# A change to a kernel

A Trainium2 kernel in raw Bass. Each change is traced through the code before it is run; then its result is given, and at the end why.

## The inputs

From the reference program:

~~~python
kernel_name = 'mk_gps_d2_gnn_r16_e8c618'
~~~

The reference program's inputs, by name, type and shape:

~~~text
x: float32 [3125, 256]
src: int32 [100000]
dst: int32 [100000]
edge_type_64: int32 [100000]
edge_weight: float32 [100000]
edge_weight_n2: float32 [100000]
L0_gnn_query_emb: float32 [256]
L0_gnn_Wq: float32 [256, 256]
L0_gnn_bq: float32 [256]
L0_gnn_Wk: float32 [256, 256]
L0_gnn_bk: float32 [256]
L0_gnn_Wv: float32 [256, 256]
L0_gnn_bv: float32 [256]
L0_gnn_rel_w: float32 [64, 64]
L0_gnn_Wo: float32 [256, 256]
L0_gnn_bo: float32 [256]
L0_gnn_gamma: float32 [256]
L0_gnn_beta: float32 [256]
L0_mix_Wq: float32 [4, 256, 256]
L0_mix_Wk: float32 [4, 256, 256]
L0_mix_Wv: float32 [4, 256, 256]
L0_mix_Wo: float32 [4, 256, 256]
L0_mix_bo: float32 [4, 256]
L0_mix_ln1_g: float32 [4, 256]
L0_mix_ln1_b: float32 [4, 256]
L0_mix_W1: float32 [4, 256, 1024]
L0_mix_b1: float32 [4, 1024]
L0_mix_W2: float32 [4, 1024, 256]
L0_mix_b2: float32 [4, 256]
L0_mix_ln2_g: float32 [4, 256]
L0_mix_ln2_b: float32 [4, 256]
L0_ffn_gate_w: float32 [256, 16]
L0_ffn_gate_b: float32 [16]
L0_ffn_w1: float32 [16, 256, 512]
L0_ffn_w2: float32 [16, 256, 512]
L0_ffn_w3: float32 [16, 512, 256]
L1_gnn_gamma: float32 [256]
L1_gnn_beta: float32 [256]
L1_gnn_W_in: float32 [256, 256]
L1_gnn_b_in: float32 [256]
L1_gnn_W_out: float32 [256, 256]
L1_gnn_b_out: float32 [256]
L1_gnn_W_x2i: float32 [512, 512]
L1_gnn_b_x2i: float32 [512]
L1_gnn_W_h2h: float32 [256, 512]
L1_mix_Wqkv: float32 [1536, 256]
L1_mix_Wout: float32 [256, 512]
L1_mix_bout: float32 [256]
L1_ffn_attention_mask: float32 [8, 1, 1, 256]
L1_ffn_wr: float32 [256, 1]
L1_ffn_br: float32 [1]
L1_ffn_w1: float32 [256, 1024]
L1_ffn_b1: float32 [1024]
L1_ffn_w2: float32 [1024, 256]
L1_ffn_b2: float32 [256]
~~~

## The kernel

This version passes the check below. Parts that the changes do not touch are left out, as marked.

~~~python
import struct
import concourse.bass as bass
from concourse import mybir
from contextlib import ExitStack
F32 = mybir.dt.float32
BF16 = mybir.dt.bfloat16
I32 = mybir.dt.int32
ALU = mybir.AluOpType
ACT = mybir.ActivationFunctionType
AX = mybir.AxisListType
ds = bass.ds
N = 3125
D = 256
P = 128
NT = -(-N // P)
TAIL = N - (NT - 1) * P
NU = 4
E = 100000
EP = 125
EC = E // EP
# ... lines 21 to 30 left out
FILL = 16
# ... lines 32 to 38 left out
NP = NT * P
# ... lines 40 to 44 left out
NX, HX, PICK = 16, 512, 2
XT = (PICK * N + NX * (P - 1)) // P
# ... lines 47 to 62 left out
class LinAtt:
# ... lines 64 to 68 left out
        sb = lambda name, shape, dt=F32: k.sb(c, "l_" + name, shape, dt)
# ... lines 70 to 73 left out
        self.Wq, self.WoT, self.M = (spare[:, j * LC * D:(j + 1) * LC * D].rearrange("p (c n) -> p c n", c=LC) for j in range(3))
# ... lines 75 to 105 left out
    def on_dve(self, dve, T, q, u):
        LH, heads = self.LH, self.heads
        wide = lambda x: x.unsqueeze(2).to_broadcast([P, LH, self.LD])
        K, V, va = self.KV[:, 0, :], self.KV[:, 1, :], self.va
# ... lines 110 to 165 left out
    def finish_dve(self, dve):
        chunks = lambda x: x.rearrange("p (c n) -> p c n", c=2)
        dve.wait_ge(self.s_bd, 1)
        dve.tensor_tensor(self.CD[:, :, :], self.DOT[:, :].rearrange("p (c n) -> p c n", c=self.LC),
                          self.bd[:, :].unsqueeze(1).to_broadcast([P, self.LC, P]), ALU.mult).then_inc(self.s_cd, 1)
# ... lines 171 to 176 left out
        dve.tensor_scalar(self.M2[:, :, :], chunks(self.pt[:, :]), 1.0 / N, None, ALU.mult)
# ... lines 178 to 193 left out
class Kernel:
    def __init__(self, nc, a):
        self.nc, self.a = nc, a
        self.ctx = ExitStack()
        self.sems, self.live = None, []
    def sb(self, ctx, name, shape, dt=F32):
        return ctx.enter_context(self.nc.sbuf_tensor(name, shape, dt))
    def pb(self, ctx, name, shape, dt=F32):
        return ctx.enter_context(self.nc.psum_tensor(name, shape, dt))
    def sem(self, name):
        s = self.sems.enter_context(self.nc.semaphore(name))
        self.live.append(s)
        return s
    def soft_sems(self, name, n):
        return [self.ctx.enter_context(self.nc.semaphore(f"{name}{i}")) for i in range(n)]
    def stage(self, build, *args):
        with ExitStack() as self.sems:
            self.live = []
            build(*args)
            with self.nc.Block() as block:
                @block.gpsimd
                def _(pool):
                    for s in self.live:
                        pool.sem_clear(s)
    def dram(self, name, shape, dt=F32):
        return self.nc.dram_tensor(name, shape, dt, kind="Internal").ap()
    def constants(self):
        nc, c = self.nc, self.ctx
        self.identf = identf = self.sb(c, "identf", [P, P])
        self.identb = identb = self.sb(c, "identb", [P, P], BF16)
        self.ones = ones = self.sb(c, "ones", [P, P])
        self.lower = lower = self.sb(c, "lower", [P, P])
        self.iota_t = iota_t = self.sb(c, "iota_t", [P, P])
        self.eps = eps = self.sb(c, "eps", [P, 1])
        self.zeros = self.sb(c, "zeros", [P, P])
        scratch = ExitStack()
        iota_i = self.sb(scratch, "iota_i", [P, P], I32)
        c_set, c_io = self.sem("c_set"), self.sem("c_io")
        with scratch, nc.Block() as block:
            @block.gpsimd
            def _(pool):
                pool.iota(iota_i[:, :], pattern=[[1, P]], base=0, channel_multiplier=0).then_inc(c_io, 1)
                pool.memset(identf[:, :], 0.0)
                pool.memset(ones[:, :], 1.0)
                pool.memset(eps[:, :], EPS)
                pool.drain()
                pool.affine_select(out=identf[:, :], in_=identf[:, :], compare_op=ALU.not_equal, fill=1.0,
                                   base=0, pattern=[[-1, P]], channel_multiplier=1).then_inc(c_set, 1)
                pool.affine_select(out=lower[:, :], in_=ones[:, :], compare_op=ALU.is_gt, fill=0.0,
                                   base=0, pattern=[[1, P]], channel_multiplier=-1)
            @block.vector
            def _(dve):
                dve.wait_ge(c_io, 1)
                dve.tensor_copy(iota_t[:, :], iota_i[:, :])
                dve.wait_ge(c_set, 1)
                dve.tensor_copy(identb[:, :], identf[:, :])
                dve.memset(self.zeros[:, :], 0.0)
    def finish_stats(self, dve, st, mean, var, n):
        dve.tensor_tensor(mean, st[:, 0:n, 1], st[:, 0:n, 4], ALU.subtract)
        dve.tensor_tensor(var, st[:, 0:n, 2], st[:, 0:n, 5], ALU.add)
        dve.drain()
        dve.tensor_tensor(mean, mean, mean, ALU.mult)
        dve.tensor_scalar(var, var, 1.0 / D, None, ALU.mult)
        dve.drain()
        dve.scalar_tensor_tensor(out=var, in0=mean, scalar=0.25, in1=var, op0=ALU.mult, op1=ALU.add)
        dve.drain()
        dve.tensor_tensor(mean, st[:, 0:n, 1], st[:, 0:n, 4], ALU.add)
        dve.drain()
        return dve.tensor_scalar(mean, mean, 0.5, None, ALU.mult)
    def split3(self, dve, parts, x, rest):
        dve.tensor_copy(parts[0], x)
        dve.drain()
        dve.tensor_tensor(rest, x, parts[0], ALU.subtract)
        dve.drain()
        dve.tensor_copy(parts[1], rest)
        dve.drain()
        dve.tensor_tensor(parts[2], rest, parts[1], ALU.subtract)
    def open_up(self):
        nc, a, XN, RES = self.nc, self.a, self.XN, self.RES
        n = self.sem
        x_in, x_st, x_sd, x_xn, x_set, z_tail = (n(f"x_{x}") for x in ("in", "st", "sd", "xn", "set", "z"))
        s_in, s_pin, s_io, s_cp, s_ior = (n(f"q_{x}") for x in ("in", "pin", "io", "cp", "ior"))
        s_oh, s_hs, s_cnt, s_hd = (n(f"q_{x}") for x in ("oh", "hs", "cnt", "hd"))
        s_p0, s_w1, s_p1 = (n(f"q_{x}") for x in ("p0", "w1", "p1"))
        s_cf, s_ct, s_cr, s_cd, s_park, s_rec = (n(f"q_{x}") for x in ("cf", "ct", "cr", "cd", "park", "rec"))
        HC, HL, HH = 50, 64, N // 64 + 1
        NB = EC // HC
        K, SG, SP = self.KEYS, self.SG, self.SP
        with ExitStack() as c:
            sb = lambda name, shape, dt=F32: self.sb(c, "q_" + name, shape, dt)
            X, st = sb("x", [P, NT, D]), sb("stats", [P, NT, 6])
            mean, var, rstd, sq = sb("mean", [P, NT]), sb("var", [P, NT]), sb("rstd", [P, NT]), sb("sq", [P, NT])
            WT, WR = sb("wt", [EP, 2, EC]), sb("wr", [EP, 2, EC])
            CF, CROW = self.CELL, sb("crow", [P, 2, 4 * P])
            DI, SI, TI = sb("di", [P, SW], I32), sb("si", [P, SW], I32), sb("ti", [P, SW], I32)
            SGI = sb("sgi", [P, LOW], I32)
            FARI, CPI = sb("fari", [EP, EC], I32), sb("cpi", [EP, 2], I32)
# ... lines 291 to 297 stand in the diff
            pp = self.pb(c, "q_pp", [P, SW])
            ph, pm = self.pb(c, "q_ph", [P, 512]), self.pb(c, "q_pm", [P, 512])
            parts = [self.REC[:, :, 0:6].rearrange("p e (w j) -> p w e j", j=3)[:, :, :, j] for j in range(3)]
            with nc.Block() as block:
                @block.sync
                def _(sp):
                    sp.wait_ge(z_tail, 1)
                    sp.dma_start(X[:, 0:NT - 1, :], a["x"][0:(NT - 1) * P, :].rearrange("(t p) d -> p t d", p=P)).then_inc(x_in, 16)
                    sp.dma_start(X[0:TAIL, NT - 1, :], a["x"][(NT - 1) * P:N, :]).then_inc(x_in, 16)
                    sp.wait_ge(x_set, 1)
                    self.fill(sp, 0, EARLY)
                    sp.wait_ge(s_cd, 16 * -(-EC // P))
                    sp.wait_ge(s_park, 16)
                @block.gpsimd
                def _(pool):
                    pool.iota(SGI[:, :], pattern=[[0, LOW]], base=0, channel_multiplier=1).then_inc(s_io, 1)
                    pool.iota(FARI[:, :], pattern=[[1, EC]], base=CELLS, channel_multiplier=EC).then_inc(s_io, 1)
                    pool.iota(NKI[:, :], pattern=[[P, NT]], base=0, channel_multiplier=1).then_inc(s_io, 1)
                    pool.iota(PI[:, :], pattern=[[0, 1]], base=0, channel_multiplier=1).then_inc(s_io, 1)
                    pool.iota(CPI[:, :], pattern=[[1, 2]], base=249, channel_multiplier=-2).then_inc(s_io, 1)
                    v = self.bd[:, :].rearrange("p (h d) -> p h d", d=32)
                    pool.affine_select(out=v, in_=self.ones[:, :].rearrange("p (h d) -> p h d", d=32), compare_op=ALU.is_ge, fill=0.0,
                                       base=0, pattern=[[-32, P // 32], [0, 32]], channel_multiplier=1)
                    pool.drain()
# ... lines 322 to 330 stand in the diff
                    dve.memset(self.ZERO[:, :], 0.0).then_inc(x_set, 1)
                    dve.memset(self.blk[:, :], 0)
                    dve.memset(K[:, 0, :], FAR)
                    dve.memset(self.rst[:, :, :], 0.0)
                    dve.wait_ge(s_io, 5)
                    dve.tensor_scalar(CPI[:, :], CPI[:, :], 23, None, ALU.logical_shift_left)
                    for j in range(LOW):
                        dve.tensor_scalar(SGI[:, j:j + 1], SGI[:, j:j + 1], j, 1, ALU.arith_shift_right, ALU.bitwise_and)
                    dve.tensor_copy(self.FARF[:, :], FARI[:, :])
                    dve.drain()
                    dve.tensor_scalar(self.C2[:, :], CPI[:, 0:1].bitcast(F32), 1.5, None, ALU.mult).then_inc(s_cp, 1)
                    dve.tensor_scalar(SG[:, :], SGI[:, :], -2.0, 1.0, ALU.mult, ALU.add)
                    dve.tensor_copy(self.pcol[:, :], PI[:, :])
                    dve.tensor_scalar(NKI[:, :], NKI[:, :], 18, BARE, ALU.logical_shift_left, ALU.bitwise_or)
                    dve.drain()
                    dve.tensor_tensor(SP[:, 1:], SG[:, 0:LOW - 1], SG[:, 1:], ALU.mult)
                    dve.wait_ge(s_in, 48)
                    live = lambda x: x[0:EP, 0:EC]
                    dve.scalar_tensor_tensor(out=CF[:, :], in0=live(SI), scalar=float(NP), in1=live(DI), op0=ALU.mult, op1=ALU.add).then_inc(s_cf, 1)
                    dve.tensor_scalar(live(YI), live(DI), HL - 1, None, ALU.bitwise_and)
                    dve.drain()
                    dve.tensor_copy(dp[:, :], live(YI))
                    dve.drain()
                    dve.tensor_scalar(live(YI), live(DI), 6, None, ALU.arith_shift_right)
                    dve.drain()
                    dve.tensor_copy(dt[:, :], live(YI))
                    dve.drain()
                    dve.wait_ge(s_ior, 1)
                    for b in range(NB):
                        need(dve, s_hs, b - 1)
# ... lines 361 to 373 stand in the diff
                            dve.tensor_tensor(sq[:, :], rstd[:, :], rstd[:, :], ALU.mult)
                            dve.drain()
                            dve.scalar_tensor_tensor(out=self.rst[:, :, 2], in0=var[:, :], scalar=float(D), in1=sq[:, :], op0=ALU.mult, op1=ALU.mult)
# ... lines 377 to 386 stand in the diff
                    dve.tensor_scalar(live(DI), live(DI), 18, 1 << 30, ALU.logical_shift_left, ALU.bitwise_or)
# ... lines 388 to 394 stand in the diff
                    dve.tensor_tensor(K[0:EP, 0, 0:EC].bitcast(I32), live(DI), live(TI), ALU.bitwise_or)
                    dve.wait_ge(s_hd, 1)
                    dve.tensor_copy(AI[:, :], pm[:, 0:NT])
                    dve.tensor_scalar(EF[:, :], pm[:, 0:NT], 0.5, float(ROW), ALU.is_lt, ALU.mult)
                    dve.drain()
                    dve.tensor_scalar(AI[:, :], AI[:, :], ROW - 1, None, ALU.bitwise_and)
                    dve.tensor_scalar(EF[:, NT - 1:], EF[:, NT - 1:], self.lower[:, TAIL:TAIL + 1], None, ALU.mult)
                    dve.drain()
                    dve.tensor_scalar(AF[:, :], AI[:, :], -1.0, float(ROW), ALU.mult, ALU.add)
                    dve.drain()
                    dve.tensor_copy(AI[:, :], AF[:, :])
                    dve.drain()
                    dve.tensor_scalar(AI[:, :], AI[:, :], ROW - 1, None, ALU.bitwise_and)
                    dve.drain()
                    dve.tensor_tensor(AF[:, :], AI[:, :], EF[:, :], ALU.add)
                    dve.drain()
                    dve.tensor_tensor(MN[:, :, :], self.iota_t[:, 0:ROW].unsqueeze(1).to_broadcast([P, NT, ROW]), AF[:, :].unsqueeze(2).to_broadcast([P, NT, ROW]), ALU.is_lt)
                    more = K[:, 0, EC:EC + NT * ROW].rearrange("p (t j) -> p t j", j=ROW)
                    dve.drain()
                    dve.copy_predicated(more, MN[:, :, :], NKI[:, :].bitcast(F32).unsqueeze(2).to_broadcast([P, NT, ROW]))
                    dve.drain()
                @block.scalar
                def _(act):
                    for dst, x in ((DI, "dst"), (SI, "src"), (TI, "edge_type_64")):
                        act.dma_start(dst[0:EP, 0:EC], a[x].rearrange("(p e) -> p e", p=EP)).then_inc(s_in, 16)
                    for w, x in enumerate(("edge_weight", "edge_weight_n2")):
                        act.dma_start(WT[:, w, :], a[x].rearrange("(p e) -> p e", p=EP)).then_inc(s_pin, 16)
                    act.activation(ior[:, :, :], self.iota_t[0:EP, 0:HL].unsqueeze(2).to_broadcast([EP, HL, HC]), ACT.Copy).then_inc(s_ior, 1)
                    act.wait_ge(s_cp, 1)
                    act.activation(self.REC[:, :, 6:7], CPI[:, 0:1].bitcast(F32).unsqueeze(1).to_broadcast([EP, EC, 1]), ACT.Copy)
                    self.load_front(act, 0)
                    self.load_back(act, 0)
                    act.wait_ge(s_pin, 32)
                    act.activation(parts[0], WT[:, :, :], ACT.Copy).then_inc(s_p0, 1)
                    for h in range(2):
                        act.wait_ge(s_ct, h + 1)
                        whole = min(4, EC // P - 4 * h)
                        cells = lambda x: x.rearrange("p (q n) -> p q n", n=P)[:, 0:whole, 0:EP]
                        last = act.activation(cells(CROW[:, h, :]), cells(pp[:, h * 512:h * 512 + 512]), ACT.Copy)
                        if whole < 4:
                            rest = slice(whole * P, whole * P + EP)
                            last = act.activation(CROW[0:EC % P, h, rest], pp[0:EC % P, h * 512:h * 512 + 512][:, rest], ACT.Copy)
                        last.then_inc(s_cr, 1)
                        act.wait_ge(s_cr, h + 1)
                        for q in range(4 * h, min(4 * h + 4, -(-EC // P))):
                            rows = min(P, EC - q * P)
                            act.dma_start(self.cell_tab[q * P:q * P + rows, :], CROW[0:rows, h, (q % 4) * P:(q % 4) * P + EP]).then_inc(s_cd, 16)
                    act.wait_ge(x_st, 1)
                    act.activation(rstd[:, :], var[:, :], ACT.Sqrt, bias=self.eps[:, :]).then_inc(x_sd, 1)
                    act.wait_ge(x_xn, NT)
                    act.dma_start(self.xn_tab.rearrange("(t p) d -> p t d", p=P), XN[:, :, :]).then_inc(s_park, 16)
                    act.activation(RES[:, :, :], XN[:, :, :], ACT.Copy)
                    act.wait_ge(s_w1, 1)
                    act.activation(parts[1], WR[:, :, :], ACT.Copy).then_inc(s_p1, 1)
                @block.tensor
                def _(pe):
                    pe.wait_ge(s_cf, 1)
                    for q in range(-(-EC // P)):
                        rows = min(P, EC - q * P)
                        last = pe.transpose(pp[0:rows, q * P:q * P + EP], CF[:, q * P:q * P + rows], self.identf[0:EP, 0:EP])
                        if q == 3:
                            last.then_inc(s_ct, 1)
# ... lines 457 to 469 stand in the diff
        return [1 << j for j in reversed(range(max(k - TOP, 0)))]
    def compare(self, dve, g, m):
        old, new = self.KEYS[:, g % 2, :], self.KEYS[:, 1 - g % 2, :]
        low = lambda x: x.rearrange("p (n t m) -> p n t m", t=2, m=m)[:, :, 0, :]
        high = lambda x: x.rearrange("p (n t m) -> p n t m", t=2, m=m)[:, :, 1, :]
        dve.tensor_tensor(low(new), low(old), high(old), ALU.min)
        dve.tensor_tensor(high(new), low(old), high(old), ALU.max).then_inc(self.s_cx, 1)
        dve.drain()
    def flip(self, dve, g, k):
        key = self.KEYS[:, g % 2, :]
        if k == 1:
            x = key.rearrange("p (n t m) -> p n t m", t=2, m=2)[:, :, 1, :]
            dve.tensor_scalar(x, x, -1.0, None, ALU.mult)
        elif k < TOP:
            x = key.rearrange("p (n q m) -> p n q m", q=4, m=1 << (k - 1))[:, :, 1:3, :]
            dve.tensor_scalar(x, x, -1.0, None, ALU.mult)
        elif k == TOP:
            dve.tensor_scalar(key[:, 0:SW // 2], key[:, 0:SW // 2], self.SG[:, 0:1], None, ALU.mult)
            dve.tensor_scalar(key[:, SW // 2:], key[:, SW // 2:], self.SG[:, 0:1], -1.0, ALU.mult, ALU.mult)
        elif k <= TOP + LOW:
            by = self.SP[:, k - TOP:k - TOP + 1] if k < TOP + LOW else self.SG[:, LOW - 1:LOW]
            dve.tensor_scalar(key, key, by, None, ALU.mult).then_inc(self.s_flip, 1)
        dve.drain()
    def sort_on_dve(self, dve):
        g, halves = 0, 0
        self.flip(dve, 0, 1)
        for k in range(1, TOP + LOW + 1):
            if k > TOP:
                yield
                yield
                halves += 2
                dve.wait_ge(self.s_ka, halves)
                for m in self.across(k):
                    self.compare(dve, g, m)
                    g += 1
                    yield
                yield
                yield
                halves += 2
                dve.wait_ge(self.s_ka, halves)
            for m in self.within(k):
                self.compare(dve, g, m)
                g += 1
                if m == 1:
                    self.flip(dve, g, k + 1)
                yield
    def turn_half(self, pe, g, halves):
        need(pe, self.s_ka, halves)
        for b in range(4):
            cols = slice((halves % 2 * 4 + b) * P, (halves % 2 * 4 + b + 1) * P)
            last = pe.transpose(self.turned[:, b * P:(b + 1) * P], self.KEYS[:, g % 2, cols], self.identf[:, :])
        last.then_inc(self.s_tk, 1)
    def sort_on_pe(self, pe):
        g, halves = 0, 0
        for k in range(1, TOP + LOW + 1):
            if k > TOP:
                pe.wait_ge(self.s_flip, k - TOP)
                for _ in range(2):
                    self.turn_half(pe, g, halves)
                    halves += 1
                    yield
                for m in self.across(k):
                    g += 1
                    yield
                pe.wait_ge(self.s_cx, g)
                for _ in range(2):
                    self.turn_half(pe, g, halves)
                    halves += 1
                    yield
            for m in self.within(k):
                g += 1
                yield
    def back_half(self, act, g, halves):
        act.wait_ge(self.s_tk, halves + 1)
        act.activation(self.KEYS[:, g % 2, halves % 2 * (SW // 2):(halves % 2 + 1) * (SW // 2)], self.turned, ACT.Copy).then_inc(self.s_ka, 1)
    def sort_on_act(self, act):
        g, halves = 0, 0
        for k in range(1, TOP + LOW + 1):
            if k > TOP:
                for _ in range(2):
                    self.back_half(act, g, halves)
                    halves += 1
# ... lines 552 to 555 left out
                for _ in range(2):
                    self.back_half(act, g, halves)
                    halves += 1
# ... lines 559 to 562 left out
    def order_rows(self):
# ... lines 564 to 568 left out
        with ExitStack() as c:
# ... lines 570 to 578 left out
            with nc.Block() as block:
# ... lines 580 to 594 left out
                def _(dve):
# ... lines 596 to 614 left out
                    halves = lambda x: x.rearrange("p (f c) -> p f c", f=2)
                    dve.tensor_tensor(halves(LW[:, :]), halves(first), BI[:, :].unsqueeze(2).to_broadcast([P, 2, P]), ALU.subtract)
                    dve.drain()
                    dve.tensor_copy(LB[:, :], LW[:, :])
                    dve.tensor_copy(TF[:, :], halves(LW[:, :])[:, :, 0])
# ... lines 620 to 623 left out
                    dve.tensor_scalar(VB[:, :], SIDX[:, :, :].rearrange("r p b -> r (p b)"), N - 0.5, -BIG, ALU.is_gt, ALU.mult)
# ... lines 625 to 649 left out
    def place_pairs(self, pool, count):
        for _ in range(count):
            if self.placed < EC:
# ... lines 653 to 667 left out
    def fill(self, eng, first, end):
        rows = NP // FILL
        for b in range(first, end):
            table, done = self.pairs[b // FILL], self.s_zero[b // FILL]
            part = table[b % FILL * rows * NP:(b % FILL + 1) * rows * NP, :].rearrange("(p d) c -> p (d c)", p=P).rearrange("p (k z) -> p k z", z=NZ)
            eng.dma_start(part, self.ZERO[:, :].unsqueeze(1).to_broadcast([P, 2 * rows * NP // P // NZ, NZ])).then_inc(done, 16)
# ... lines 674 to 756 left out
    def att_rows(self, keep):
# ... lines 758 to 760 left out
        s_set, s_rel, s_oh, s_q, s_k, s_sc, s_d, s_ex, s_va, s_vw, s_a, s_ev = (n(f"a_{x}") for x in (
# ... lines 762 to 767 left out
        with ExitStack() as c:
# ... lines 769 to 784 left out
            with nc.Block() as block:
                @block.sync
                def _(sp):
                    for half in range(2):
                        sp.dma_start(relf[half * NREL:(half + 1) * NREL, :], a["L0_gnn_rel_w"]).then_inc(s_rel, 16)
                    def step(i, u):
                        on, t, r = tile(i, u, 0, UB, RB)
                        if on and r % HB2 == 0:
                            h = t // HB2 % AHEAD
                            need(sp, s_oh, t // HB2 - AHEAD + 1)
# ... lines 795 to 804 left out
                def _(pool):
                    for t in range(RB):
# ... lines 807 to 811 left out
                        for j in range(ROW):
                            pool.indirect_dma_start(KV[t % UB][:, j, :], None, self.kv_tab, bass.IndirectOffsetOnAxis(self.SIDX[:, t * ROW + j:t * ROW + j + 1], 0),
                                                    bounds_check=N - 1, oob_is_err=False).then_inc(s_got[t % UB], 16)
                @block.vector
                def _(dve):
# ... lines 817 to 825 left out
                    for half in range(2):
                        part = slice(half * NREL, (half + 1) * NREL)
# ... lines 828 to 830 left out
                    def onehots(q):
# ... lines 832 to 834 left out
                        for w, here in enumerate((self.pcol, pc2)):
                            dve.tensor_scalar(ohT[:, h, w, :, :], dlb[:, g, :, :], here[:, :], None, ALU.is_equal)
                        dve.tensor_scalar(otT[:, h, :, :], tyb[:, g, :, :], pc64[:, :], None, ALU.is_equal).then_inc(s_oh, 1)
# ... lines 838 to 840 left out
                    for q in range(RB // 2 + 1):
# ... lines 842 to 844 left out
                        for t in both if on else ():
                            dve.wait_ge(s_q, t + 1)
                            dve.wait_ge(s_got[t % UB], 16 * ROW * (t // UB + 1))
                            dve.tensor_tensor(byhead(t1[:, t % 2, :, :]), byhead(KV[t % UB][:, :, 0:D]), rel[t % NQ].unsqueeze(2).to_broadcast(deep), ALU.add)
                        for t in range(2 * q - 2, 2 * q) if q else ():
                            v = t % NV
                            dve.wait_ge(s_ex, q)
                            dve.tensor_tensor(VW[:, v, 0:HV, :, 0:HD], KV[t % UB][:, 0:HV, D:].rearrange("p j (h d) -> p j h d", h=HEADS),
                                              VW[:, v, 0:HV, :, HD:].to_broadcast([P, HV, HEADS, HD]), ALU.mult).then_inc(s_vw, 1)
                        if on:
                            dve.drain()
                            for t in both:
                                dve.tensor_tensor(t1[:, t % 2, :, :], t1[:, t % 2, :, :], pq[t % NQ][:, 0:D].unsqueeze(1).to_broadcast([P, ROW, D]), ALU.mult).then_inc(s_k, 1)
# ... lines 858 to 863 left out
                            dve.tensor_tensor(x, x, self.VB[:, ds(2 * q * ROW, 2 * ROW)].rearrange("p (x j) -> p x j", x=2).unsqueeze(3).to_broadcast([P, 2, ROW, HEADS]), ALU.add)
# ... lines 865 to 867 left out
                            dve.tensor_tensor(x, x, top.unsqueeze(2).to_broadcast([P, 2, ROW, HEADS]), ALU.subtract).then_inc(s_d, 1)
# ... lines 869 to 887 left out
                def _(pe):
# ... lines 889 to 891 left out
                    def step(i, u):
# ... lines 893 to 895 left out
                        if on:
                            b, h, g = t % NQ, t // HB2 % NH, t % HB2
                            if g == 0:
                                pe.wait_ge(s_oh, t // HB2 + 1)
# ... lines 900 to 922 left out
    def tail_bias(self, dve, g):
        these = self.RES[:, g * self.GT:(g + 1) * self.GT, :]
        dve.tensor_tensor(these, these, self.fbrow.unsqueeze(1).to_broadcast([P, self.GT, D]), ALU.add)
# ... lines 926 to 996 left out
    def att_nodes(self):
# ... lines 998 to 1002 left out
        s_oh, s_sc, s_pv, s_acc = (n(f"n_{x}") for x in ("oh", "sc", "pv", "acc"))
# ... lines 1004 to 1007 left out
        with ExitStack() as c:
# ... lines 1009 to 1035 left out
            dirs = (slice(None), slice(None, None, -1))
            with nc.Block() as block:
# ... lines 1038 to 1059 left out
                def _(dve):
# ... lines 1061 to 1092 left out
                    dve.tensor_copy(ends[:, 2:4, 1:], ends[:, 2:4, 0:1].to_broadcast([P, 2, HEADS - 1]))
# ... lines 1094 to 1125 left out
                    def step(i, u):
# ... lines 1127 to 1129 left out
                        if on:
                            need(dve, s_pv, t - (UB - 1))
                            dve.tensor_scalar(oh[:, r % UB, :], self.iota_t[:, 0:P], self.DLC[:, at(t)], None, ALU.is_equal).then_inc(s_oh, 1)
# ... lines 1133 to 1173 left out
                def _(pe):
# ... lines 1175 to 1207 left out
                    def step(i, u):
                        on, t, r = tile(i, u, 1, 2 * UB, RB)
                        if on:
                            pe.wait_ge(s_oh, t + 1)
# ... lines 1212 to 1219 left out
    def att_out(self):
# ... lines 1221 to 1228 left out
        with ExitStack() as c:
# ... lines 1230 to 1234 left out
            row, alt, rowT = sb("rows", [P, 2, D]), sb("alt", [P, 2, D]), sb("rowT", [P, 2, 2, P])
# ... lines 1236 to 1239 left out
            with nc.Block() as block:
                @block.sync
                def _(sp):
# ... lines 1243 to 1245 left out
                    for g in range(NT // 5):
                        part = slice(g * 5, g * 5 + 5)
# ... lines 1248 to 1250 left out
                    sp.dma_start(X[0:TAIL, NT - 1, :], a["x"][(NT - 1) * P:N, :]).then_inc(s_x, 16)
# ... lines 1252 to 1261 left out
                def _(dve):
                    dve.memset(X[:, NT - 1, :], 0.0).then_inc(s_x, 1)
                    dve.tensor_scalar(none[:, :, :], total, 0.0, None, ALU.is_equal)
# ... lines 1265 to 1268 left out
                    def step(i, u):
                        on, t, r = tile(i, u, 0, NU, NT)
                        if on:
# ... lines 1272 to 1275 left out
                            dve.tensor_tensor(heads(alt[:, b, :]), heads(VS[:, at(t), :].squeeze(1)), none[:, at(t), :].squeeze(1).unsqueeze(2).to_broadcast([P, HEADS, HD]), ALU.mult)
# ... lines 1277 to 1342 left out
    def load_front(self, eng, layer):
# ... lines 1344 to 1346 left out
        for j, x in enumerate(("ln1_g", "ln1_b")):
            eng.dma_start(self.cols[:, 2 * j:2 * j + 2], w(x).rearrange("(c p) -> p c", p=P)).then_inc(self.s_front, 16)
        eng.dma_start(self.brow[:, 0, :], w("bo").partition_broadcast(P)).then_inc(self.s_front, 16)
    def load_back(self, eng, layer):
        w = lambda x: self.a["L0_mix_" + x][at(layer), :].squeeze(0)
        for first, size, x in ((4, 2, "ln2_g"), (6, 2, "ln2_b"), (8, 8, "b1")):
            eng.dma_start(self.cols[:, first:first + size], w(x).rearrange("(c p) -> p c", p=P)).then_inc(self.s_back, 16)
        eng.dma_start(self.brow[:, 1, :], w("b2").partition_broadcast(P)).then_inc(self.s_back, 16)
        eng.dma_start(self.Wo[:, :, :], self.a["L0_mix_Wo"][at(layer), :, :].squeeze(0).rearrange("(c p) f -> p c f", p=P)).then_inc(self.s_back, 16)
    def mix0(self):
# ... lines 1357 to 1367 left out
        with ExitStack() as c:
# ... lines 1369 to 1371 left out
            g1, b1, g2, b2, bf = (self.cols[:, x:x + k] for x, k in ((0, 2), (2, 2), (4, 2), (6, 2), (8, FC)))
            mean, rstd = sb("mean", [P, NT]), sb("rstd", [P, NT])
            row, rowT = sb("rows", [P, 2, D]), sb("rowT", [P, 2, 2, P])
# ... lines 1375 to 1387 left out
            crow, same, place = sb("crow", [EP, 2, MT, EP]), sb("same", [EP, 2, 2, MT, EP], BF16), sb("place", [EP, 2, MT])
# ... lines 1389 to 1392 left out
            met = [banks[b][0:EP, 0:8 * MT].rearrange("p (e j) -> p e j", j=8) for b in (6, 7)]
# ... lines 1394 to 1398 left out
            for layer in range(LAYERS):
# ... lines 1400 to 1410 left out
                def load_cells(eng, m):
                    need(eng, s("dE"), m - 1)
                    eng.dma_start(crow[:, m % 2, :, :], self.cell_tab[edges(m), :].partition_broadcast(EP)).then_inc(cell(m), 16)
                def compare_cells(dve, m):
                    dve.wait_ge(cell(m), 16 * (m // 2) + 16)
                    need(dve, s("dP"), m - 1)
                    dve.tensor_tensor(same[:, m % 2, 0, :, :], crow[:, m % 2, :, :], self.CELL[:, edges(m)].unsqueeze(2).to_broadcast([EP, MT, EP]), ALU.is_equal)
                    twins = lambda x: x.rearrange("p (q w) n -> p q w n", w=2)
                    for w in range(2):
                        other = self.CELL[:, edges(m)].rearrange("p (q w) -> p q w", w=2)[:, :, 1 - w]
                        last = dve.tensor_tensor(twins(same[:, m % 2, 1, :, :])[:, :, w, :], twins(crow[:, m % 2, :, :])[:, :, w, :], other.unsqueeze(2).to_broadcast([EP, MT // 2, EP]), ALU.is_equal)
# ... lines 1422 to 1444 left out
                with nc.Block() as block:
# ... lines 1446 to 1481 left out
                    def _(dve):
# ... lines 1483 to 1489 left out
                        def step(i, u):
# ... lines 1491 to 1498 left out
                            if on:
                                dve.wait_ge(s("mm"), t + 1)
                                dve.tensor_copy(VX[:, at(t), :, 0:P], pv[r % 2].rearrange("p (c n) -> p c n", c=2)).then_inc(s("v"), 1)
                                rows = slice(0, TAIL if isinstance(t, int) and t == NT - 1 else P)
                                need(dve, s("cm"), t)
                                dve.wait_ge(s("qk"), t + 1)
                                dve.tensor_tensor(CM[rows, :], CM[rows, :], QK[rows, at(t), D:], ALU.max).then_inc(s("cm"), 1)
                                dve.tensor_tensor(H[:, at(t), :], H[:, at(t), :], brow[:, 0, :].unsqueeze(1), ALU.add)
# ... lines 1507 to 1536 left out
                        def step(i, u):
# ... lines 1538 to 1550 left out
                            if on0:
                                dve.tensor_tensor(mh(QD[:, b0, :]), mh(QK[:, at(t0), 0:D].squeeze(1)), qm[:, b0, :].unsqueeze(2).to_broadcast([P, MH, MD]), ALU.subtract).then_inc(s("qd"), 1)
                            dve.drain()
                            if on:
                                dve.tensor_tensor(mh(QE[:, b, :]), mh(QE[:, b, :]), qs[:, b, :].unsqueeze(2).to_broadcast([P, MH, MD]), ALU.mult).then_inc(s("qr"), 1)
# ... lines 1556 to 1569 left out
                        def rows(g):
# ... lines 1571 to 1576 left out
                            dve.tensor_tensor(these, these, brow[:, 1, :].unsqueeze(1).to_broadcast([P, GT, D]), ALU.add)
                            dve.drain()
                        rows(0)
                        for g in range(NG + 1):
# ... lines 1581 to 1592 left out
                            if g + 1 < NG:
                                rows(g + 1)
# ... lines 1595 to 1659 left out
                    def _(pe):
# ... lines 1661 to 1690 left out
                        def step(i, u):
                            on, t, r = tile(i, u, 0, NU, NT)
                            if on:
                                pe.wait_ge(s("ek"), t + 1)
                                first, final = isinstance(t, int) and t == 0, isinstance(t, int) and t == NT - 1
                                rows = slice(0, TAIL if final else P)
                                for ch in range(2):
                                    last = pe.matmul(pcx[ch], EK[rows, r % 2, ch * P:(ch + 1) * P], VX[rows, at(t), ch, :], start=first, stop=final)
# ... lines 1699 to 1774 left out
    def route(self, ctx, xs_tab):
# ... lines 1776 to 1780 left out
        s_in, s_st, s_sd, s_xn, s_tr, s_tt, s_mm, s_lg, s_d, s_e, s_oh, s_pf, s_z, s_slot, s_turn = (n(f"r_{x}") for x in (
            "in", "st", "sd", "xn", "tr", "tt", "mm", "lg", "d", "e", "oh", "pf", "z", "slot", "turn"))
        s_sc = self.soft_sems("r_sc", NU)
        with ExitStack() as c:
# ... lines 1785 to 1799 left out
            wide = lambda x: x.unsqueeze(2).to_broadcast([P, NT, NX])
            iota_e = self.iota_t[:, 0:NX].unsqueeze(1).to_broadcast([P, NT, NX])
            with nc.Block() as block:
# ... lines 1803 to 1810 left out
                def _(dve):
# ... lines 1812 to 1822 left out
                    for m, oh in ((m1, OH1), (m2, OH2)):
# ... lines 1824 to 1831 left out
                        dve.tensor_tensor(oh[:, :, :], iota_e, wide(ix[:, :]), ALU.is_equal)
# ... lines 1833 to 1838 left out
                    dve.tensor_tensor(OH[:, :, :], OH1[:, :, :], OH2[:, :, :], ALU.add).then_inc(s_oh, 1)
# ... lines 1840 to 1872 left out
                    dve.tensor_tensor(TMP[:, :, :], TMP[:, :, :], tb[:, :].unsqueeze(1).to_broadcast([P, NT, NX]), ALU.add)
# ... lines 1874 to 1895 left out
                def _(pe):
# ... lines 1897 to 1914 left out
                    pe.wait_ge(s_oh, 1)
# ... lines 1916 to 1918 left out
                def _(pool):
# ... lines 1920 to 1922 left out
                    def step(i, u):
                        on, t, r = tile(i, u, 0, NU, NT)
                        if on:
                            rows = TAIL if isinstance(t, int) and t == NT - 1 else P
                            need(pool, s_sc[r], i * 32)
                            for j in range(2):
                                pool.sem_inc(s_turn, 1)
                                pool.indirect_dma_start(xs_tab, bass.IndirectOffsetOnAxis(SLOT[0:rows, t, j:j + 1], 0), XN[0:rows, t, :], None).then_inc(s_sc[r], 16)
# ... lines 1931 to 1934 left out
    def experts(self, xs_tab, ys_tab):
        nc, a, XTILE = self.nc, self.a, self.XTILE
        n = self.sem
        HC = HX // P
# ... lines 1939 to 1942 left out
        with ExitStack() as c:
# ... lines 1944 to 1946 left out
            W1, W2, W3 = sb("W1", [P, XU, 2, HX]), sb("W2", [P, XU, 2, HX]), sb("W3", [P, XU, HC, D])
            sl, hid, hidT, ys = sb("sl", [P, 2, HX]), sb("hid", [P, 2, HX]), sb("hidT", [P, 2, HC, P]), sb("ys", [P, 2, D])
            pt = pb("pt", [P, 2, P])
            ph1, ph2 = [pb(f"ph1{b}", [P, HX]) for b in range(2)], [pb(f"ph2{b}", [P, HX]) for b in range(2)]
            pht = pb("pht", [P, HC, P])
            py = [pb(f"py{b}", [P, D]) for b in range(2)]
            with nc.Block() as block:
# ... lines 1954 to 2017 left out
                def _(pe):
                    def step(i, u):
# ... lines 2020 to 2026 left out
                        if on:
# ... lines 2028 to 2031 left out
                            for W, ph in ((W1, ph1), (W2, ph2)):
                                for ch in range(2):
                                    last = pe.matmul(ph[b][:, :], xT[:, b, ch, :], W[:, r, ch, :], start=ch == 0, stop=ch == 1)
                            last.then_inc(s_h, 1)
                        on, t, r = tile(i, u, 2, XU, XT)
                        if on:
                            pe.wait_ge(s_hid, t + 1)
                            need(pe, s_ht, t)
                            for f in range(HC):
# ... lines 2041 to 2043 left out
                        if on:
# ... lines 2045 to 2048 left out
                            for f in range(HC):
                                last = pe.matmul(py[b][:, :], hidT[:, b, f, :], W3[:, r, f, :], start=f == 0, stop=f == HC - 1)
# ... lines 2051 to 2084 left out
    def batch_norm(self, HB, FIO):
# ... lines 2086 to 2091 left out
        with ExitStack() as c:
# ... lines 2093 to 2101 left out
            with nc.Block() as block:
# ... lines 2103 to 2115 left out
                def _(pool):
                    self.place_pairs(pool, EC - self.placed)
# ... lines 2118 to 2121 left out
                def _(dve):
                    self.norm_rows(dve, rmean[:, :], rstd[:, :], s_st, s_rt, s_xn)
                    dve.wait_ge(s_sum, 1)
                    dve.tensor_scalar(mean[:, :], psum[:, :], 1.0 / N, None, ALU.mult)
# ... lines 2126 to 2144 left out
                def _(act):
# ... lines 2146 to 2151 left out
                    act.activation(var[:, :], pvar[:, :], ACT.Sqrt, scale=1.0 / N, bias=self.eps[:, :]).then_inc(s_sd, 1)
# ... lines 2153 to 2160 left out
                def _(pe):
                    for t in range(NT):
                        rows = slice(0, TAIL if t == NT - 1 else P)
                        pe.wait_ge(s_xn, t + 1)
                        last = pe.matmul(psum[:, :], self.ones[rows, :], XN[rows, t, :], start=t == 0, stop=t == NT - 1)
                    last.then_inc(s_sum, 1)
                    def step(i, u):
                        on, t, r = tile(i, u, 0, NU, NT)
                        if on:
                            first, final = isinstance(t, int) and t == 0, isinstance(t, int) and t == NT - 1
                            rows = slice(0, TAIL if final else P)
                            pe.wait_ge(s_sqr, t + 1)
                            last = pe.matmul(pvar[:, :], self.ones[rows, :], sq[rows, r % 2, :], start=first, stop=final)
# ... lines 2174 to 2196 left out
    def load_strip(self, sp, t, place):
        PC = 2 * NP // 4
# ... lines 2199 to 2203 left out
    def add_tables(self, pool, t, j, place):
        PC = 2 * NP // 4
        strip = place[:, :, :].rearrange("p t d -> p (t d)")
        pool.wait_ge(self.s_whole[0 if place is self.RES else 1], j * 16 + 16)
        for q in range(4):
            cols = slice(q * PC, (q + 1) * PC)
            pool.wait_ge(self.s_part[q % 2], t * 32 + (q // 2 * 16 + 16))
            pool.tensor_tensor(strip[:, cols], strip[:, cols], self.PART[:, q % 2, :], ALU.add).then_inc(self.s_sum, 1)
# ... lines 2212 to 2317 left out
    def gates(self, HB, FIO, AIN):
# ... lines 2319 to 2322 left out
        with ExitStack() as c:
# ... lines 2324 to 2330 left out
            pm = [pb(f"pm{b}", [P, D]) for b in range(2)]
            with nc.Block() as block:
# ... lines 2333 to 2347 left out
                def _(dve):
                    for t in range(NT + 1):
# ... lines 2350 to 2353 left out
                        if t:
# ... lines 2355 to 2357 left out
                            dve.tensor_tensor(RES[:, e, :], RES[:, e, :], pm[b][:, :], ALU.add)
# ... lines 2359 to 2383 left out
                def _(pe):
                    ones, ident = self.ones[0:1, :], self.identf[:, :]
                    for t in range(NT + 1):
# ... lines 2387 to 2398 left out
                        if t:
# ... lines 2400 to 2406 left out
                            pe.matmul(pm[b][:, :], ones, bo[:, :], start=True, stop=False)
                            for ch in range(2):
                                last = pe.matmul(pm[b][:, :], rowT[:, b, 2 + ch, :], self.M2[:, ch, :], start=False, stop=ch == 1)
# ... lines 2410 to 2415 left out
    def last_ffn(self, w_tab, out):
# ... lines 2417 to 2419 left out
        KEEP = max(1, N // 2) - 1
# ... lines 2421 to 2424 left out
        with ExitStack() as c:
# ... lines 2426 to 2440 left out
            with nc.Block() as block:
                @block.sync
                def _(sp):
# ... lines 2444 to 2457 left out
                    sp.dma_start(out[(NT - 1) * P:N, :], RES[0:TAIL, NT - 1, :]).then_inc(s_out, 16)
                    sp.wait_ge(s_out, 16 * (NG + 1))
                @block.vector
                def _(dve):
# ... lines 2462 to 2494 left out
                    dve.tensor_scalar(cand[:, :], G[:, :], gs[:, :], None, ALU.is_equal).then_inc(s_cd, 1)
# ... lines 2496 to 2578 left out
    def run(self, out):
# ... lines 2580 to 2582 left out
        self.pairs, self.cell_tab = [self.dram(f"pairs{h}", [CELLS + E, 2]) for h in range(2)], self.dram("cell_tab", [EC, EP])
# ... lines 2584 to 2589 left out
        RECS = self.sb(table, "REC", [P, EC, 8], BF16)
        self.REC, self.FARC = RECS[0:EP, :, :], self.sb(table, "FARC", [EP, EC])
# ... lines 2592 to 2595 left out
        with ExitStack() as rows:
            self.KEYS = self.sb(rows, "KEYS", [P, 2, SW])
            self.SIDX, self.VB = (self.KEYS[:, j, 0:RB * ROW] for j in range(2))
            self.SIDX = self.SIDX.bitcast(I32)
            self.DLC, self.NDR = self.sb(rows, "DLC", [P, RB]), self.sb(rows, "NDR", [P, SW // ROW])
            self.MASK = self.sb(rows, "MASK", [P, 2, RB])
            self.blk, self.pcol = self.sb(rows, "blk", [1, RB + 2 * UB], I32), self.sb(rows, "pcol", [P, 1])
            with ExitStack() as cells:
                self.CELL, self.FARF, self.C2 = self.sb(cells, "CELL", [EP, EC]), self.sb(cells, "FARF", [EP, EC]), self.sb(cells, "C2", [EP, 1])
                self.ZERO = self.sb(cells, "ZERO", [P, NZ])
                self.Wqkv, self.Wo = self.sb(cells, "Wqkv", [P, 2, 3 * D]), self.sb(cells, "Wo", [P, 2, D])
                self.cols, self.brow = self.sb(cells, "cols", [P, 16]), self.sb(cells, "brow", [P, 2, D])
# ... lines 2608 to 2642 left out
def kernel(**inputs):
# ... lines 2644 to 2651 left out
    out = nc.dram_tensor("out_0_dram", (N, D), F32, kind="ExternalOutput").ap()
# ... lines 2653 to 2655 left out
~~~

## The check

Each version is built for the chip and then run in the instruction-level simulator with its race detector on. The run must end, and the outputs must be finite and agree with the reference within bounds. A version can fail by a data race, a semaphore race, a deadlock, NaN or inf, wrong values, a read of memory that it has not written, or a refusal by the build. The simulator fills memory that was never written with NaN and refuses most reads of bytes that still belong to an earlier tile. The race detector takes semaphore waits and drains, with what follows from them, as order. Queue order serves between TensorE's matmuls and transposes, except in the row-tile case below; on another engine it does not order a compute instruction's write after an earlier compute instruction's read, whatever the distance. It also counts as data races, when nothing orders them, two engines on one PSUM bank and 32-partition quadrant, reads included; two matmuls from different row tiles of one tiling mode into one bank and quadrant; and two Pool instructions in which different Q7 cores both read or both write the same 16 partitions, the cores being counted from each operand's start partition. A wait on an engine's compute instruction covers its earlier compute instructions. Most reads of SBUF or PSUM bytes last written under another tensor's name are refused, padding included.

## Change 1, to the kernel above

~~~diff
--- before.py
+++ after.py
@@ -291,7 +291,7 @@
             YI = sb("yi", [P, SW], I32)
             ohp, oht, ior = sb("ohp", [EP, 2, HL, HC], BF16), sb("oht", [EP, 2, HH, HC], BF16), sb("ior", [EP, HL, HC], BF16)
             dp, dt = sb("dp", [EP, EC], BF16), sb("dt", [EP, EC], BF16)
-            CNT, UP = sb("cnt", [HL, 2 * NT]), sb("up", [HL, P])
+            CNT, SWAP = sb("cnt", [P, 2 * NT, 2]), sb("swap", [P, P])
             NKI, PI = sb("nki", [P, NT], I32), sb("pi", [P, 1], I32)
             AI, AF, EF = sb("ai", [P, NT], I32), sb("af", [P, NT]), sb("ef", [P, NT])
             MN = sb("mn", [P, NT, ROW], I32)
@@ -322,9 +322,9 @@
                     pool.affine_select(out=v, in_=v, compare_op=ALU.is_ge, fill=0.0,
                                        base=31, pattern=[[32, P // 32], [0, 32]], channel_multiplier=-1)
                     pool.memset(self.REC[:, :, 7:8], 2.0 ** 121)
-                    pool.memset(UP[:, 0:HL], 0.0)
-                    pool.tensor_copy(UP[:, HL:], self.identf[0:HL, 0:HL])
-                    pool.memset(CNT[:, HH:], 0.0).then_inc(s_rec, 1)
+                    for w in range(2):
+                        pool.tensor_copy(SWAP[:, w * HL:w * HL + HL], self.identf[:, HL - w * HL:P - w * HL])
+                    pool.memset(CNT[:, HH:, :], 0.0).then_inc(s_rec, 1)
                 @block.vector
                 def _(dve):
                     dve.memset(X[:, NT - 1, :], 0.0).then_inc(z_tail, 1)
@@ -361,13 +361,13 @@
                         cols = slice(b * HC, b * HC + HC)
                         dve.tensor_tensor(ohp[:, b % 2, :, :], dp[:, cols].unsqueeze(1).to_broadcast([EP, HL, HC]), ior[:, :, :], ALU.is_equal)
                         dve.tensor_tensor(oht[:, b % 2, :, :], dt[:, cols].unsqueeze(1).to_broadcast([EP, HH, HC]), ior[:, 0:HH, :], ALU.is_equal).then_inc(s_oh, 1)
-                        if b == 1:
+                        if b == 4:
                             dve.wait_ge(x_in, 32)
                             with dve.Fori(0, NT) as t:
                                 dve.bn_stats(st[:, at(t), :], X[:, at(t), :])
                             dve.drain()
                             self.finish_stats(dve, st, mean[:, :], var[:, :], NT).then_inc(x_st, 1)
-                        elif b == 2:
+                        elif b == 6:
                             dve.wait_ge(x_sd, 1)
                             dve.reciprocal(rstd[:, :], rstd[:, :])
                             dve.drain()
@@ -377,10 +377,10 @@
                             with dve.Fori(0, NT) as t:
                                 dve.tensor_scalar(XN[:, at(t), :], X[:, at(t), :], mean[:, at(t)], rstd[:, at(t)],
                                                   ALU.subtract, ALU.mult).then_inc(x_xn, 1)
-                        elif b == 8:
+                        elif b == 9:
                             dve.wait_ge(s_p0, 1)
                             dve.tensor_tensor(WR[:, :, :], WT[:, :, :], parts[0], ALU.subtract).then_inc(s_w1, 1)
-                        elif b == 10:
+                        elif b == 12:
                             dve.wait_ge(s_p1, 1)
                             dve.tensor_tensor(parts[2], WR[:, :, :], parts[1], ALU.subtract)
                     dve.tensor_tensor(self.FARC[:, :], CF[:, :], self.FARF[:, :], ALU.subtract)
@@ -388,7 +388,7 @@
                     dve.tensor_scalar(live(SI), live(SI), 6, None, ALU.logical_shift_left)
                     dve.wait_ge(s_rec, 1)
                     dve.wait_ge(s_hs, NB)
-                    dve.tensor_copy(CNT[:, 0:HH], ph[0:HL, 0:HH]).then_inc(s_cnt, 1)
+                    dve.tensor_copy(CNT[:, 0:HH, :], ph[:, 0:2 * HH].rearrange("p (j h) -> p h j", j=2)).then_inc(s_cnt, 1)
                     dve.drain()
                     dve.tensor_tensor(live(DI), live(DI), live(SI), ALU.bitwise_or)
                     dve.drain()
@@ -457,13 +457,18 @@
                     last.then_inc(s_ct, 1)
                     for b in range(NB):
                         pe.wait_ge(s_oh, b + 1)
-                        for e in range(HC):
-                            last = pe.matmul(ph[0:HL, 0:HH], ohp[:, b % 2, :, e], oht[:, b % 2, :, e], start=b == 0 and e == 0, stop=b == NB - 1 and e == HC - 1)
+                        for e in range(0, HC, 2):
+                            two = slice(e, e + 2)
+                            last = pe.matmul(ph[:, 0:2 * HH], ohp[:, b % 2, :, two].rearrange("p q e -> p e q"), oht[:, b % 2, :, two].rearrange("p q e -> p e q"),
+                                             start=b == 0 and e == 0, stop=b == NB - 1 and e == HC - 2)
                         last.then_inc(s_hs, 1)
                     pe.wait_ge(s_cnt, 1)
-                    halves = CNT[:, :].rearrange("p (t w) -> p w t", w=2)
-                    pe.matmul(pm[:, 0:NT], self.identf[0:HL, :], halves[:, 0, :], start=True, stop=False)
-                    pe.matmul(pm[:, 0:NT], UP[:, :], halves[:, 1, :], start=False, stop=True).then_inc(s_hd, 1)
+                    halves = CNT[:, :, :].rearrange("p (t w) j -> p w j t", w=2)
+                    for w in range(2):
+                        for j in range(2):
+                            rows = slice(j * HL, j * HL + HL)
+                            last = pe.matmul(pm[:, 0:NT], (self.identf if w == j else SWAP)[rows, :], halves[rows, w, j, :], start=w + j == 0, stop=w + j == 2)
+                    last.then_inc(s_hd, 1)
     def within(self, k):
         return [1 << j for j in reversed(range(min(k, TOP)))]
     def across(self, k):
~~~

### Trace

1. The diff, hunk by hunk.
   - Allocation: `CNT` goes from [64, 50] to [P, 50, 2]. `UP` [64, 128] becomes `SWAP` [128, 128].
   - Pool block: two copies from `identf` fill `SWAP`, and the memset of the `CNT` tail becomes 3-D. `s_rec` still rises on that memset.
   - DVE loop: the side jobs move from b = 1, 2, 8, 10 to b = 4, 6, 9, 12 (semaphores `x_in`, `x_st`, `x_sd`, `x_xn`, `s_p0`, `s_w1`, `s_p1`).
   - DVE evacuation: `CNT[:, 0:HH, :]` is copied from `ph[:, 0:2*HH]`, signalling `s_cnt`.
   - PE: the histogram takes two edges per matmul into `ph`, and four matmuls replace two into `pm[:, 0:NT]`, signalling `s_hd`.

2. Constants. NT = ceil(3125/128) = 25. HL = 64, HH = 3125//64 + 1 = 49. EC = 800, HC = 50, NB = 16. `CNT` has 50 entries of 2 floats, 400 bytes a partition against 200. `SWAP` takes 512 bytes, as `UP` did. Growth is 200 bytes, and the total cannot be formed from the printed lines.

3. `SWAP` fill. For w = 0, `SWAP[:, 0:64]` takes `identf[:, 64:128]`, so row 64+q has its one in column q. For w = 1, `SWAP[:, 64:128]` takes `identf[:, 0:64]`, so row q has its one in column 64+q. Every column is written. `identf` was finished in the earlier block of `constants`. Do different Q7 cores meet on partitions here? Source and destination both start at partition 0, so each core stays on its own 16. All of it is SBUF, which GpSimd may access.

4. Who orders `SWAP` and the `CNT` tail before PE reads them? Pool ends with `.then_inc(s_rec, 1)`, and a wait on it covers the earlier Pool instructions. DVE does `dve.wait_ge(s_rec, 1)` before the copy that raises `s_cnt`, and PE does `pe.wait_ge(s_cnt, 1)`. The chain closes. The memset covers index 49 and the copy covers 0 to 48, so all 50 entries are written, on all 128 partitions.

5. Moved side jobs: can they deadlock?
   - b = 4 waits `x_in` 32, fed by sync after `z_tail`, and then raises `x_st`.
   - ACT reaches `act.wait_ge(x_st, 1)` after `s_pin`, `s_p0` and both `s_ct` values. PE raises `s_ct` from transposes that need only `s_cf`, which is raised before the loop. ACT then raises `x_sd`.
   - b = 6 waits `x_sd` and raises `x_xn` 25 times.
   - ACT's `act.wait_ge(x_xn, NT)` passes, then it waits `s_w1`, which b = 9 raises after `s_p0`.
   - ACT raises `s_p1`, and b = 12 waits for it.

   All four indices lie below 16 and keep the producer order. No cycle appears.

6. Double buffering of the one-hots. At b the DVE does `need(dve, s_hs, b - 1)`. At b = 2 this needs one finished PE group, which was slot 0. At b = 15 it needs 14 groups, so group 13 in slot 1 is done. PE waits `s_oh` at b+1 and raises `s_hs` once per b on its last matmul. Counts match `dve.wait_ge(s_hs, NB)`.

7. Histogram operands. For e = 0, `two` = 0:2. The stationary operand is [125, 2, 64], steps 1 and 50, giving 128 columns. The moving operand is [125, 2, 49], giving 98 columns. Partitions come from dim 0 with K = 125, and both operands are bf16. The output is 128 × 98 fp32, 392 bytes, inside one bank. The last trip is e = 48, and `e == HC - 2` is 48, so stop is set. The start at b = 0, e = 0 covers every row and column that later matmuls add to.

8. Meaning of `ph`. Row j·64+q, column j'·49+h counts pairs of edge j with edge j'. The useful blocks have j = j'. The copy puts `ph[r, j'*49+h]` at `CNT[r, h, j']`, both shapes being [128, 49, 2]. The off-diagonal blocks are finite and later unread. Counts are exact in fp32. The values are sound.

9. Final matmuls, by hand. `rows = slice(j * HL, j * HL + HL)`.
   - w=0, j=0: `identf[0:64, :]` with `CNT` rows 0:64, start True.
   - w=0, j=1: `SWAP[64:128, :]` with rows 64:128.
   - w=1, j=0: `SWAP[0:64, :]` with rows 0:64.
   - w=1, j=1: `identf[64:128, :]` with rows 64:128, stop True, then `s_hd`.

   Destination node 64h+q with h = 2t+w must land in pm[64w+q, t]. Row j·64+q maps to column w·64+q in each of the four, so the sum is right arithmetically. Each moving view has 25 columns with step 4 elements.

10. Are these four matmuls ordered among themselves? Each has K = 64. Two start at SBUF partition 0 and two at partition 64. The Trainium skill's TensorE page takes the row tile from where the operands start in SBUF, so the first and third run on row tile 0 and the second and fourth on row tile 64, all in the same 64-row mode. All four write `pm[:, 0:25]`: same bank, all four quadrants, the very same bytes. The removed pair used `identf[0:HL, :]` and `UP[:, :]`, both starting at partition 0, hence one row tile.

11. Does anything close this? Between (w=0, j=0) and (w=0, j=1) no wait, semaphore or drain stands. The only increment is on the last matmul, for DVE. The check says queue order does not serve across row tiles, and it counts two matmuls from different row tiles of one mode into one bank and quadrant as a data race. The skill's PSUM page, under bank collisions, measures such a pair raising the collision error or giving silently wrong sums. Completion in program order does not help, since the tiles run concurrently and their writes can meet in the bank. The suspicion stands.

12. Could the histogram matmuls have the same trouble? Their K is 125 from partition 0, one full-height row tile, so queue order serves. The transposes into `pp` contract over 125 partitions from 0 too. The DVE read of `pm` waits `s_hd`, and its `ph` read waits `s_hs` at 16. PE writes `pm` meanwhile only after `s_cnt`.

13. Weighing. Addressing, counts, side-job order and initialisation all close. The fault found is the unordered alternation of row tiles 0 and 64 into `pm`. It is present on every schedule, since no wait ever separates the four matmuls, and it is met in `open_up`. A build refusal is a lesser possibility, on the two-level stationary pattern, though nothing printed forbids it. The forecast is a data race on the PSUM bank of `q_pm`.

Verdict before the run: it fails with a data race (chance of passing: 5 in 100).

### Result

The version was refused by the build.

~~~text
AssertionError: matmul: the stationary operand (lhsT) lowers to [[6400, 125], [1, 2], [50, 64]], which must be a [K, M] pattern with exactly one free dimension (got 3 dims including the partition dim); slice or rearrange lhsT so its free dims merge (the compiler back end: "RHS AP can only have one free dimension")
  line 2616, in run: self.stage(self.open_up)
  line 212, in stage: build(*args)
  line 449, in open_up: @block.tensor
  line 462, in _: last = pe.matmul(ph[:, 0:2 * HH], ohp[:, b % 2, :, two].rearrange("p q e -> p e q"), oht[:, b % 2, :, two].rearrange("p q e -> p e q"),
~~~

## Trying a fix

The message concerns `ohp`, the stationary operand of the histogram matmul. Its slot and row lengths give partition step 2·64·50 = 6400 over 125 partitions. `two` with the rearrange "p q e -> p e q" adds [1, 2] and [50, 64]. Those merge only if the outer step is 64·50 = 3200, yet it is 1, so two free dimensions remain where one is allowed. A repair needs 128 columns at one step. Pairing edge e with e + 25 gives offsets 50q + 25j, one step of 25, without touching the DVE comparisons. Rows of `ph` then become 2q + j. The four last matmuls must follow, and they also hold the row-tile race of steps 10 and 11. Contracting all 128 rows against every second column of `identf` cures both and leaves `SWAP` without a use.

~~~diff
--- before.py
+++ after.py
@@ -292,5 +292,5 @@
             ohp, oht, ior = sb("ohp", [EP, 2, HL, HC], BF16), sb("oht", [EP, 2, HH, HC], BF16), sb("ior", [EP, HL, HC], BF16)
             dp, dt = sb("dp", [EP, EC], BF16), sb("dt", [EP, EC], BF16)
-            CNT, SWAP = sb("cnt", [P, 2 * NT, 2]), sb("swap", [P, P])
+            CNT = sb("cnt", [P, 2 * NT, 2])
             NKI, PI = sb("nki", [P, NT], I32), sb("pi", [P, 1], I32)
             AI, AF, EF = sb("ai", [P, NT], I32), sb("af", [P, NT]), sb("ef", [P, NT])
@@ -323,6 +323,4 @@
                                        base=31, pattern=[[32, P // 32], [0, 32]], channel_multiplier=-1)
                     pool.memset(self.REC[:, :, 7:8], 2.0 ** 121)
-                    for w in range(2):
-                        pool.tensor_copy(SWAP[:, w * HL:w * HL + HL], self.identf[:, HL - w * HL:P - w * HL])
                     pool.memset(CNT[:, HH:, :], 0.0).then_inc(s_rec, 1)
                 @block.vector
@@ -389,5 +387,5 @@
                     dve.wait_ge(s_rec, 1)
                     dve.wait_ge(s_hs, NB)
-                    dve.tensor_copy(CNT[:, 0:HH, :], ph[:, 0:2 * HH].rearrange("p (j h) -> p h j", j=2)).then_inc(s_cnt, 1)
+                    dve.tensor_copy(CNT[:, 0:HH, :], ph[:, 0:2 * HH].rearrange("p (h j) -> p h j", j=2)).then_inc(s_cnt, 1)
                     dve.drain()
                     dve.tensor_tensor(live(DI), live(DI), live(SI), ALU.bitwise_or)
@@ -458,15 +456,15 @@
                     for b in range(NB):
                         pe.wait_ge(s_oh, b + 1)
-                        for e in range(0, HC, 2):
-                            two = slice(e, e + 2)
-                            last = pe.matmul(ph[:, 0:2 * HH], ohp[:, b % 2, :, two].rearrange("p q e -> p e q"), oht[:, b % 2, :, two].rearrange("p q e -> p e q"),
-                                             start=b == 0 and e == 0, stop=b == NB - 1 and e == HC - 2)
+                        paired = lambda x: x.rearrange("p q (j e) -> p (q j) e", j=2)
+                        for e in range(HC // 2):
+                            last = pe.matmul(ph[:, 0:2 * HH], paired(ohp[:, b % 2, :, :])[:, :, e], paired(oht[:, b % 2, :, :])[:, :, e],
+                                             start=b == 0 and e == 0, stop=b == NB - 1 and e == HC // 2 - 1)
                         last.then_inc(s_hs, 1)
                     pe.wait_ge(s_cnt, 1)
                     halves = CNT[:, :, :].rearrange("p (t w) j -> p w j t", w=2)
+                    pick = self.identf[:, :].rearrange("p (q j) -> p j q", j=2)
                     for w in range(2):
                         for j in range(2):
-                            rows = slice(j * HL, j * HL + HL)
-                            last = pe.matmul(pm[:, 0:NT], (self.identf if w == j else SWAP)[rows, :], halves[rows, w, j, :], start=w + j == 0, stop=w + j == 2)
+                            last = pe.matmul(pm[w * HL:w * HL + HL, 0:NT], pick[:, j, :], halves[:, w, j, :], start=j == 0, stop=j == 1)
                     last.then_inc(s_hd, 1)
     def within(self, k):
~~~

Both histogram operands now have one free dimension, 128 and 98 columns at step 25. Selecting row 2q + j into pm[64w + q] keeps the counts right, and unwanted parities meet zeros. Every closing matmul spans all 128 rows, so no second row tile appears. Each half of `pm` opens its own group in its own quadrants. Space shrinks by `SWAP`. The new risk is an output starting at partition 64, or the merged view being refused; both look acceptable. Chance of passing: 84 in 100.

The patched version passed the check.

The pass confirms the layout: the build takes the stationary operand as one free dimension, and an output starting at partition 64 is accepted. The patched version was not run on a chip. The patch cures the refusal and keeps two edges per matmul, giving up adjacent pairs and `SWAP`. That the old closing matmuls raced is not proven, as no run reached them. No other printed place needs the mend.

## Why change 1 failed

The rule comes from the message: lhsT must be a [K, M] pattern with exactly one free dimension, and two dimensions, each of count above 1, merge into one only where the outer step equals the inner step times the inner count. Before the change the stationary operand was `ohp[:, b % 2, :, e]`, a single dimension of 64 columns at step 50, so nothing had to merge.

On a chip. The build refuses this version, so no program exists and nothing reaches a chip.

The trace in hindsight. Step 7 had the deciding pattern: "The stationary operand is [125, 2, 64], steps 1 and 50, giving 128 columns." It multiplied the counts and checked dtype, K and bank, but did not ask whether the two free dims merge. Step 13 mentioned a refusal on this very pattern and set it aside because "nothing printed forbids it", which closes a suspicion on the absence of a rule. Its statement that addressing closes was therefore false for this operand, and the data race that it forecast is not what stopped the version.

Steps 10 and 11 named a second fault: final matmuls alternating between row tiles 0 and 64 into `pm[:, 0:NT]`. It was not run, since the build stopped first, and it ranked second even if real. The patched version does not have it: `pick[:, j, :]` and `halves[:, w, j, :]` span all 128 partitions from 0, so all four matmuls read the full height of the array. Their outputs differ only in the column tile, and the two halves of `pm` share no partition.

To carry over. When a change packs several column groups into one matmul's stationary operand, write out its [step, count] pairs and test that the free dims merge, outer step equal to inner step times inner count. A build refusal found this way comes before any race in the same block.
